# A change to a kernel

A Trainium2 kernel in raw Bass. Each change is traced through the code before it is run; then its result is given, and at the end why.

## The inputs

From the reference program:

~~~python
kernel_name = 'mk_gnn_preln_d4_gnn_r8_75f967'
~~~

The reference program's inputs, by name, type and shape:

~~~text
x: float32 [12500, 128]
src: int32 [200000]
dst: int32 [200000]
edge_attr_16: float32 [200000, 16]
edge_attr_6: float32 [200000, 6]
edge_type_8: int32 [200000]
L0_gnn_Wq: float32 [128, 128]
L0_gnn_bq: float32 [128]
L0_gnn_Wk: float32 [128, 128]
L0_gnn_bk: float32 [128]
L0_gnn_Wv: float32 [128, 128]
L0_gnn_bv: float32 [128]
L0_gnn_Ws: float32 [128, 128]
L0_gnn_bs: float32 [128]
L0_gnn_Wg: float32 [384, 1]
L0_gnn_bg: float32 [1]
L0_gnn_gamma: float32 [128]
L0_gnn_beta: float32 [128]
L0_gnn_alpha: float32 []
L1_gnn_weight: float32 [8, 128, 128]
L1_gnn_self_weight: float32 [128, 128]
L2_gnn_W_edge: float32 [16, 128]
L2_gnn_b_edge: float32 [128]
L2_gnn_W1: float32 [128, 256]
L2_gnn_b1: float32 [256]
L2_gnn_gamma: float32 [256]
L2_gnn_beta: float32 [256]
L2_gnn_W2: float32 [256, 128]
L2_gnn_b2: float32 [128]
L3_gnn_W: float32 [128, 128]
L3_gnn_b: float32 [128]
L3_gnn_We: float32 [6, 128]
L3_gnn_be: float32 [128]
~~~

## The kernel

This version passes the check below. Parts that the changes do not touch are left out, as marked.

~~~python
from contextlib import ExitStack
import numpy as np
import concourse.bass as bass
from concourse import mybir
from concourse.alu_op_type import AluOpType as ALU
P = 128
F = 128
N = 12500
E = 200000
R = 8
H = 4
D = F // H
D1 = D + 1
HD = H * D1
W = -(-N // P)
NP = W * P
ET = -(-E // P)
LAST = N - (W - 1) * P
GT = 4
RING = 8
NREC = 4
RG = 4
BT = RG * GT
TILES = -(-(ET * P + W * (P - 1)) // P)
GROUPS = -(-TILES // BT) * RG
NT = GROUPS * GT
BLOCKS = NT // BT
CH = 32
CHUNKS = -(-ET // CH)
MOVES = -(-ET // BT)
C7 = 7
G4 = 4
WIN4 = [(w, min(G4, W - w)) for w in range(0, W, G4)]
IDX, IDX8, LOC, TYP, ONE, ATT = range(6)
# ... lines 35 to 40 stand in the diff
AX = mybir.AxisListType.X
SIDES = ("dst", "src")
FAR = {"dst": "src", "src": "dst"}
COLS = {"dst": CD, "src": CS}
def wide(ap, n):
    return ap.unsqueeze(2).to_broadcast([ap.shape[0], ap.shape[1], n])
def over(ap, m):
    return ap.unsqueeze(1).to_broadcast([ap.shape[0], m, ap.shape[1]])
def row_of(ap):
    return ap.rearrange("(a n) -> a n", a=1)
def windows_of(e, win, first, n):
    return e.bass.values_load_multi_w_load_instructions(win[0:1, first:first + n], engines=[e.engine],
# ... lines 53 to 56 left out
def build_program(nc, a, out):
    ctx = ExitStack()
    with ctx:
        k = Kernel()
        k.nc, k.a, k.out = nc, a, out
        k.sem = lambda name: ctx.enter_context(nc.semaphore(name))
        k.sb = lambda name, shape, dt=F32: ctx.enter_context(nc.sbuf_tensor(name, shape, dt))
# ... lines 64 to 71 left out
        k.banks = ctx.enter_context(nc.psum_tensor("banks", [P, 8, 512], F32))
        k.psum = [k.banks[:, i, :] for i in range(8)]
        k.totals = k.banks[:, 0:2, :].rearrange("p b n -> p (b n)")[:, 0:(W + 1) * R].rearrange("p (w r) -> p w r", r=R)
        k.win = {"dst": k.sb("win_dst", [1, NT], I32), "src": k.sb("win_src", [1, NT], I32)}
        k.row_src = k.sb("row_src", [P, ET], I32)
        k.s_rec = [k.sem(f"s_rec{i}") for i in range(NREC)]
        k.rec_base = 0
        k.s_ring = [k.sem(f"s_ring{i}") for i in range(RING)]
        k.ring_base = 0
        k.s_store = [k.sem(f"s_store{i}") for i in range(4)]
        k.store_base = [0] * 4
        k.s_mark, k.s_product, k.s_sum = k.sem("s_mark"), k.sem("s_product"), k.sem("s_sum")
        k.s_weigh, k.s_flat, k.s_look, k.s_turn = (k.sem(f"s_{n}") for n in ("weigh", "flat", "look", "turn"))
        k.passes = k.relations = 0
        k.s_var, k.s_std, k.s_norm, k.s_h = (k.sem(f"s_{n}") for n in ("var", "std", "norm", "h"))
        k.s_chain = k.sem("s_chain")
        k.chain = 0
        k.norms = k.rows = 0
        constants(k)
        sort_edges(k)
        k.acc_flat = k.sb("acc", [P, (W + 1) * (F + 17)])
        part = lambda n: k.acc_flat[:, 0:(W + 1) * n].rearrange("p (w n) -> p w n", n=n)
        k.acc, k.acc17, k.acc7 = part(F), part(F + 17), part(F + 7)
# ... lines 95 to 99 left out
        attention_to_relation(k)
        relation_pass(k, "dst")
        relation_pass(k, "src")
        gine_tables(k)
        sum_pass(k, "src", k.acc17, 17)
        gine_end(k)
        sum_pass(k, "dst", k.acc7, 7)
        edge_conv_end(k)
def scratch(k, ctx, phase):
    return lambda name, shape, dt=F32: ctx.enter_context(k.nc.sbuf_tensor(f"{name}_{phase}", shape, dt))
def constants(k):
    k.col_i = k.sb("col_i", [P, P], I32)
# ... lines 112 to 121 stand in the diff
        e.memset(k.ident[:, :], 0.0).then_inc(s_made, 1)
        e.wait_ge(s_made, 3)
        e.affine_select(out=k.ident[:, :], in_=k.ident[:, :], compare_op=ALU.not_equal, fill=1.0, base=0,
# ... lines 125 to 139 stand in the diff
    for j in range(CHUNKS):
        yield "dst", j
        if j < first:
            continue
        for m in range(CHUNKS * (j - first) // span, CHUNKS * (j + 1 - first) // span):
            yield "src", m
        for w in range(done, W * (j + 1 - first) // span):
            yield "window", w
        done = W * (j + 1 - first) // span
def chunk(j):
    return j % 2, j * CH, min(CH, ET - j * CH)
def scattered(j):
    return 16 * sum(chunk(i)[2] for i in range(j % 2, j + 1, 2))
def sort_edges(k):
    a = k.a
    with ExitStack() as ctx:
        sb = scratch(k, ctx, "sort")
        typ_i = sb("typ_i", [P, ET], I32)
        typ = sb("typ", [P, ET])
        node = {s: sb(f"node_{s}", [P, ET], I32) for s in SIDES}
        idx8 = {s: sb(f"idx8_{s}", [P, ET], I32) for s in SIDES}
        loc = {s: sb(f"loc_{s}", [P, ET]) for s in SIDES}
        row = {"dst": sb("row_dst", [P, ET], I32), "src": k.row_src}
        tmp_i = sb("tmp_i", [P, ET], I32)
# ... lines 164 to 169 left out
        tiles_i = sb("tiles_i", [P, W], I32)
        tiles = sb("tiles", [P, W])
        ends = sb("ends", [P, W])
        base = sb("base", [P, W])
        end_col = sb("end_col", [W, 1])
        step_i = sb("step_i", [W, NT], I32)
        passed = sb("passed", [W, NT])
        blank = {s: sb(f"blank_{s}", [P, BT, COLS[s]]) for s in SIDES}
# ... lines 178 to 188 left out
        s_in, s_w4 = k.sem("s_in"), k.sem("s_w4")
        s_blank, s_fill, s_steps, s_staged1 = k.sem("s_blank"), {s: k.sem(f"s_fill_{s}") for s in SIDES}, k.sem("s_steps"), k.sem("s_stage_ones")
        s_rank, s_total, s_ends, s_passed = k.sem("s_rank"), k.sem("s_total"), k.sem("s_ends"), k.sem("s_passed")
        s_att = {s: [k.sem(f"s_att_{s}{i}") for i in range(2)] for s in SIDES}
        s_staged = {s: k.sem(f"s_staged_{s}") for s in SIDES}
        s_out = {s: [k.sem(f"s_out_{s}{i}") for i in range(2)] for s in SIDES}
        s_x = [k.sem(f"s_x{i}") for i in range(2)]
        s_ht, s_tr, s_mm, s_qv, s_kept = (k.sem(f"s_{n}") for n in ("ht", "tr", "mm", "qv", "kept"))
        s_kstore = [k.sem(f"s_kstore{i}") for i in range(4)]
# ... lines 198 to 202 left out
        at = {}
        chunks = W // C7
        def ranks(e):
# ... lines 206 to 208 left out
            for i, s in enumerate(SIDES):
                e.wait_ge(s_rank, n)
                e.tensor_scalar(tmp_i[:, :], node[s][:, :], 7, None, ALU.arith_shift_right).then_inc(s_rank, 1)
# ... lines 212 to 214 left out
                e.tensor_scalar(tmp_i[:, :], node[s][:, :], P - 1, None, ALU.bitwise_and).then_inc(s_rank, 1)
                e.wait_ge(s_rank, n + 3)
                e.tensor_copy(loc[s][:, :], tmp_i[:, :]).then_inc(s_rank, 1)
                e.scalar_tensor_tensor(out=idx8[s][:, :], in0=node[FAR[s]][:, :], scalar=float(R), in1=typ_i[:, :],
                                       op0=ALU.mult, op1=ALU.add).then_inc(s_rank, 1)
# ... lines 220 to 240 left out
                e.tensor_tensor(base[:, :], ends[:, :], tiles[:, :], ALU.subtract).then_inc(s_rank, 1)
                e.wait_ge(s_rank, n + 6)
                e.tensor_scalar(base[:, :], base[:, :], float(P), -1.0, ALU.mult, ALU.add).then_inc(s_rank, 1)
                e.wait_ge(s_rank, n + 7)
                e.tensor_tensor(base[:, :], base[:, :], pb[:, 0:W], ALU.add).then_inc(s_rank, 1)
                n += 8
                e.wait_ge(s_rank, n)
                for w in range(W):
# ... lines 249 to 253 left out
                    e.tensor_tensor_scan(rank[:, b, :], hit[:, b, :], hit[:, b, :], base[:, w:w + 1], ALU.add, ALU.bypass).then_inc(s_rank, 1)
# ... lines 255 to 264 left out
                e.scalar_tensor_tensor(out=row[s][:, :], in0=row[s][:, :], scalar=float(NT), in1=tmp_i[:, :],
                                       op0=ALU.mult, op1=ALU.add).then_inc(s_rank, 1)
# ... lines 267 to 275 left out
                for c in range(0, NT, 512):
                    m = min(512, NT - c)
                    e.wait_ge(s_passed, n - at["passed", s] + 1 + i * -(-NT // 512))
# ... lines 279 to 297 left out
        def tensor(e):
            for i, s in enumerate(SIDES):
                e.wait_ge(s_rank, at["count", s])
                e.matmul(pt[:, 0:W], k.ones[:, :], count[:, :], start=True, stop=True)
                e.matmul(pb[:, 0:W], k.before[:, :], count[:, :], start=True, stop=True).then_inc(s_total, 1)
                e.wait_ge(s_rank, at["row", s])
                e.transpose(pt[0:W, 0:P], ends[:, :], k.ident[:, :]).then_inc(s_ends, 1)
                for j, c in enumerate(range(0, NT, 512)):
                    m = min(512, NT - c)
                    e.wait_ge(s_rank, at["passed", s] + j)
                    e.matmul(ps[0:1, 0:m], k.ones[0:W, 0:1], passed[:, c:c + m], start=True, stop=True).then_inc(s_passed, 1)
            e.wait_ge(s_rank, at["windows", "src"])
            for w in range(W):
                b, s = w % 2, w % 4
                e.wait_ge(k.s_h, w + 1)
                if w >= 2:
                    e.wait_ge(s_ht, w - 1)
                e.transpose(k.psum[b][:, 0:P], h[:, b, :], k.ident[:, :]).then_inc(s_tr, 1)
                bank = k.psum[2 + s]
                if not w:
                    e.wait_ge(s_w4, 8 * 16)
                if w >= 4:
                    e.wait_ge(s_qv, w - 3)
                    e.wait_ge(s_kept, w - 3)
                e.wait_ge(s_ht, w + 1)
                e.matmul(bank[:, :], ht[:, b, :], w4[:, :, :].rearrange("p a f -> p (a f)"), start=True, stop=False)
                e.matmul(bank[:, :], k.ones[0:1, :], b4[:, :, :].rearrange("p a f -> p (a f)"), start=False, stop=True).then_inc(s_mm, 1)
        def staged(e, s, j):
            b, c, n = chunk(j)
            if j == 0:
                e.wait_ge(s_staged1, 2)
                e.wait_ge(s_rank, at["row", s])
# ... lines 330 to 337 left out
            e.copy(to[:, b, 0:n, ATT:], att[s][:, b, 0:n, :]).then_inc(s_staged[s], 1)
        def scalar(e):
            for kind, j in sort_steps():
# ... lines 341 to 350 left out
                e.activation(h[:, b, :], xin[:, c % 2, i, :], ACT.Relu, bias=moments[:, c % 2, i, 0:1],
                             scale=moments[:, c % 2, i, 1:2]).then_inc(k.s_h, 1)
# ... lines 353 to 355 left out
                e.copy(ht[:, b, :], k.psum[b][:, 0:P]).then_inc(s_ht, 1)
# ... lines 357 to 361 left out
                e.copy(kept[:, s, F:2 * F], bank[:, 3 * F:4 * F]).then_inc(s_kept, 1)
        def gpsimd(e):
            for i, s in enumerate(SIDES):
                e.memset(blank[s][:, :, :], 0.0).then_inc(s_blank, 1)
                e.wait_ge(s_blank, 2 * i + 1)
                e.memset(blank[s][:, :, LOC:LOC + 1], -1.0).then_inc(s_blank, 1)
            e.iota(step_i[:, :], [[1, NT]], base=0, channel_multiplier=0).then_inc(s_steps, 1)
# ... lines 369 to 383 left out
        def sync(e):
            e.dma_start(node["src"][:, :], a["src"].rearrange("(p t) -> p t", p=P)).then_inc(s_in, 16)
            e.dma_start(node["dst"][:, :], a["dst"].rearrange("(p t) -> p t", p=P)).then_inc(s_in, 16)
# ... lines 387 to 390 left out
            for i, s in enumerate(SIDES):
                e.wait_ge(s_blank, 2 * i + 2)
                for b in range(BLOCKS):
                    e.dma_start(k.rec[s][:, b * BT:(b + 1) * BT, :], blank[s][:, :, :]).then_inc(s_fill[s], 16)
# ... lines 395 to 428 left out
def normalize(k, e, x, stats, moments, n, c):
# ... lines 430 to 440 left out
    e.scalar_tensor_tensor(out=moments[:, 0:n, 0], in0=moments[:, 0:n, 0], scalar=-1.0, in1=moments[:, 0:n, 1],
                           op0=ALU.mult, op1=ALU.mult).then_inc(k.s_norm, 1)
# ... lines 443 to 445 left out
class Stream:
    def __init__(self, k, s, recs, far=None):
        self.k, self.rec, self.recs, self.far = k, k.rec[s], recs, far
        self.rec_base, self.ring_base = k.rec_base, k.ring_base
    def load(self, e, c):
        e.dma_start(self.recs[:, c % NREC, :, :], self.rec[:, c * BT:(c + 1) * BT, :]).then_inc(self.k.s_rec[c % NREC], 16)
    def loaded(self, g):
        c = g // RG
        return self.k.s_rec[c % NREC], self.rec_base + 16 * (c // NREC + 1)
    def gather(self, e, g, table, column):
        for t in range(GT):
            index = self.rows(g, column, column + 1)[:, t, :].bitcast(I32)
# ... lines 458 to 461 left out
    def rows(self, g, lo, hi):
        t = g % RG * GT
        return self.recs[:, g // RG % NREC, t:t + GT, lo:hi]
    def close(self):
        self.k.rec_base += 16 * (BLOCKS // NREC)
        if self.far is not None:
            self.k.ring_base += 16 * GT * (GROUPS // RING)
assert BLOCKS % NREC == 0 and GROUPS % RING == 0
def steps(leads):
    for step in range(-max(leads), GROUPS):
        yield [step + lead if 0 <= step + lead < GROUPS else None for lead in leads]
def attention_pass(k):
    keys, acc, col = k.x, k.sums, k.col
    top = k.sb("top", [P, W + 1, H])
    with ExitStack() as ctx:
        sb = scratch(k, ctx, "att")
        st = Stream(k, "dst", sb("recs", [P, NREC, BT, CD]), sb("far", [P, RING, GT, 2 * F]))
# ... lines 479 to 490 stand in the diff
        drop = sb("drop", [P, 4, GT, H])
        over_top = sb("over_top", [P, 2, GT * H])
        mix = sb("mix", [P, 2, GT, HD + R])
        mixed = [mix[:, b, :, 0:HD].rearrange("p t (h d) -> p t h d", h=H) for b in (0, 1)]
        away = sb("away", [P, GT, P], BF16)
        moved = sb("moved", [P, NREC, BT, CS])
        sums = [k.psum[t // 2][:, t % 2 * (HD + R):(t % 2 + 1) * (HD + R)] for t in range(GT)]
# ... lines 498 to 517 stand in the diff
                    e.wait_ge(s_sum, 2 * GT * (c - NREC + 1) * RG)
                st.load(e, c)
                if c < MOVES:
                    b, n = c % NREC, columns(c)
                    if c >= NREC:
                        e.wait_ge(s_placed[b], placed(c - NREC))
                    e.dma_start(moved[:, b, 0:n, :], k.raw_src[:, c * BT:c * BT + n, :]).then_inc(s_moved[b], 16)
            e.wait_ge(s_keys, 16)
        def gpsimd(e):
# ... lines 527 to 532 stand in the diff
                if g >= RING:
                    e.wait_ge(s_mix, g - RING + 1)
                st.gather(e, g, k.table_qv, IDX)
                c, first = g // RG, g % RG * GT
                if c >= MOVES:
                    continue
                b = c % NREC
                if first == 0:
                    e.wait_ge(s_moved[b], 16 * (c // NREC + 1))
                for i in range(first, min(first + GT, columns(c))):
                    t = c * BT + i
                    e.indirect_dma_start(out=flat_src, out_offset=bass.IndirectOffsetOnAxis(ap=k.row_src[:, t:t + 1], axis=0),
                                         in_=moved[:, b, i, :], in_offset=None).then_inc(s_placed[b], 16)
# ... lines 546 to 552 stand in the diff
                        e.wait_ge(s_hot, g5)
# ... lines 554 to 564 stand in the diff
                        e.wait_ge(s_product, g5 - 7)
                    e.activation(hot[:, g5 % 8, :, :], away[:, :, :], ACT.Relu, bias=k.ones[:, 0:1], scale=-1.0).then_inc(s_hot, 1)
                if g1 is not None:
                    e.wait_ge(s_hot, g1 + 1)
                    if g1 >= 2:
                        e.wait_ge(s_product, g1 - 1)
                    e.copy(hot_f[:, g1 % 2, :, :], hot[:, g1 % 8, :, :]).then_inc(s_widen, 1)
                    e.wait_ge(s_below, g1 + 1)
                    e.activation(mixed[g1 % 2][:, :, :, D], over_top[:, g1 % 2, :].rearrange("p (t h) -> p t h", t=GT),
                                 ACT.Exp).then_inc(s_weight, 1)
                    e.wait_ge(s_top, (GT + 2) * (g1 + 1))
                    e.activation(drop[:, g1 % 4, :, :], drop[:, g1 % 4, :, :], ACT.Exp).then_inc(s_fade, 1)
                if g5 is not None:
                    e.wait_ge(s_turn, g5 + 1)
# ... lines 579 to 603 stand in the diff
                    if g4 >= 1:
                        e.wait_ge(s_score, 4 * (g4 - 1) + 1)
                    for t in range(GT):
                        i = e.matmul(key_rows[:, t, :], hot_t[:, g4 % 4, t, :], keys[:, bass.ds(at[t], 1), :].rearrange("p a f -> p (a f)"),
                                     start=True, stop=True)
                    i.then_inc(s_key, 1)
                if g2 is not None:
                    spreads(g2, 0)
# ... lines 612 to 617 stand in the diff
                        i = e.matmul(top_rows[:, t * H:(t + 1) * H], hot_t[:, g1 % 4, t, :], new_top[:, g1 % 2, t, :], start=True, stop=True)
                    i.then_inc(s_top_row, 1)
                if g2 is not None:
                    spreads(g2, 1)
                if g5 is not None:
                    e.wait_ge(s_hot, g5 + 1)
                    if g5 >= 4:
# ... lines 625 to 633 stand in the diff
                    if g1 >= 1:
                        e.wait_ge(s_sum, 2 * GT * g1)
                    for t in range(GT):
                        i = e.matmul(sums[t], hot_f[:, g1 % 2, t, :], mix[:, g1 % 2, t, :], start=True, stop=True)
# ... lines 638 to 644 stand in the diff
                    e.wait_ge(s_reduce, 2 * (g + 1))
                    if g >= 2:
                        e.wait_ge(s_fade, g - 1)
                mine = top[:, bass.ds(at[g][t], 1), :].rearrange("p a h -> p (a h)")
                if g or t:
                    e.wait_ge(s_top, (GT + 2) * g + t)
                e.tensor_tensor(old_top[:, g % 2, t, :], mine, mine, ALU.max)
                e.tensor_tensor(mine, mine, tile_top[:, g % 2, t, :], ALU.max).then_inc(s_top, 1)
            def fade_sum(g, t):
                if t == 0:
                    at[g] = windows_of(e, win, g * GT, GT)
                    e.wait_ge(s_fade, g + 1)
                mine = acc[:, bass.ds(at[g][t], 1), 0:HD].rearrange("p a (h d) -> p (a h) d", h=H)
                if g or t:
                    e.wait_ge(s_sum, 2 * GT * g + 2 * t)
                e.tensor_tensor(mine, mine, wide(drop[:, g % 4, t, :], D1), ALU.mult).then_inc(s_sum, 1)
            def gather_up(g, t):
                if t == 0:
                    e.wait_ge(s_product, g + 1)
                mine = acc[:, bass.ds(at[g][t], 1), :].rearrange("p a c -> p (a c)")
                e.wait_ge(s_sum, 2 * GT * g + 2 * t + 1)
                e.tensor_tensor(mine, mine, sums[t], ALU.add).then_inc(s_sum, 1)
            def tile_tops(g, half):
                e.wait_ge(s_spread, 2 * g + half + 1)
                t = 2 * half
# ... lines 670 to 675 stand in the diff
                    fade_sum(g0, 0)
                if g1 is not None:
                    running_top(g1, 1)
                if g3 is not None:
                    e.wait_ge(s_score, 4 * g3 + 1)
                    e.tensor_reduce(score[:, g3 % 4, :], qk[:, :, :].rearrange("p t (h d) -> p (t h) d", h=H), AX, ALU.add).then_inc(s_score, 1)
                if g1 is not None:
                    running_top(g1, 2)
                if g0 is not None:
                    gather_up(g0, 0)
                if g1 is not None:
                    running_top(g1, 3)
                if g0 is not None:
                    fade_sum(g0, 1)
                if g1 is not None:
                    e.wait_ge(s_top, (GT + 2) * g1 + GT)
# ... lines 692 to 700 stand in the diff
                    e.wait_ge(s_top, (GT + 2) * g1 + GT + 1)
# ... lines 702 to 708 stand in the diff
                    e.wait_ge(s_top_row, g1 + 1)
                    e.tensor_tensor(over_top[:, g1 % 2, :], score[:, g1 % 4, :], top_rows, ALU.subtract).then_inc(s_below, 1)
                if g0 is not None:
                    gather_up(g0, 2)
                if g2 is not None:
                    tile_tops(g2, 0)
                if g0 is not None:
                    fade_sum(g0, 3)
                if g1 is not None:
                    if g1 >= 2:
                        e.wait_ge(s_product, g1 - 1)
                    e.tensor_tensor(mix[:, g1 % 2, :, HD:], over(col[:, 0:R], GT), st.rows(g1, TYP, TYP + 1).to_broadcast([P, GT, R]), ALU.is_equal)
                    e.wait_ge(s_weight, g1 + 1)
                    e.tensor_tensor(mixed[g1 % 2][:, :, :, 0:D], st.far[:, g1 % RING, :, F:2 * F].rearrange("p t (h d) -> p t h d", h=H),
                                    mixed[g1 % 2][:, :, :, D:D1].to_broadcast([P, GT, H, D]), ALU.mult).then_inc(s_mix, 1)
                if g0 is not None:
                    gather_up(g0, 3)
                if g2 is not None:
                    tile_tops(g2, 1)
                if g4 is not None:
                    e.wait_ge(s_key, g4 + 1)
                    e.wait_ge(*st.gathered(g4))
                    if g4 >= 1:
                        e.wait_ge(s_score, 4 * (g4 - 1) + 2)
                    e.tensor_tensor(qk[:, :, :], st.far[:, g4 % RING, :, 0:F], key_rows, ALU.mult).then_inc(s_score, 1)
# ... lines 734 to 739 left out
        st.close()
def count_edges(k):
    with ExitStack() as ctx:
        sb = scratch(k, ctx, "count")
        st = Stream(k, "src", sb("recs", [P, NREC, BT, CS]))
        zero = sb("zero", [P, 512], BF16)
        hot = sb("hot", [P, NREC, BT, P], BF16)
        kind = sb("kind", [P, NREC, BT, R], BF16)
        s_zero, s_marked, s_counted, s_total = (k.sem(f"s_c_{n}") for n in ("zero", "marked", "counted", "total"))
        def sync(e):
            for c in range(BLOCKS):
                if c >= NREC:
                    e.wait_ge(s_counted, c - NREC + 1)
                st.load(e, c)
        def vector(e):
            e.memset(zero[:, :], 0.0).then_inc(s_zero, 1)
            for c in range(BLOCKS):
                b = c % NREC
                e.wait_ge(*st.loaded(c * RG))
                if c >= NREC:
                    e.wait_ge(s_counted, c - NREC + 1)
# ... lines 761 to 766 left out
        def tensor(e):
            e.wait_ge(s_zero, 1)
            for i in range(2):
                e.matmul(k.psum[i], zero[:, 0:P], zero[:, :], start=True, stop=True)
            for c in range(BLOCKS):
                at = windows_of(e, k.win["src"], c * BT, BT)
                e.wait_ge(s_marked, 2 * (c + 1))
                for t in range(BT):
                    i = e.matmul(k.totals[:, bass.ds(at[t], 1), :].rearrange("p a r -> p (a r)"), hot[:, c % NREC, t, :],
                                 kind[:, c % NREC, t, :], start=False, stop=True, skip_group_check=True)
                i.then_inc(s_counted, 1)
# ... lines 778 to 782 left out
def attention_to_relation(k):
    a = k.a
    with ExitStack() as ctx:
        sb = scratch(k, ctx, "rel_tables")
# ... lines 787 to 801 left out
        s_par, s_rest, s_z, s_gate, s_used = (k.sem(f"s_r_{n}") for n in ("par", "rest", "z", "gate", "used"))
        s_skip = [k.sem(f"s_r_skip{i}") for i in range(2)]
        s_tr, s_ht, s_mm, s_lo, s_hi, s_own = (k.sem(f"s_r_{n}") for n in ("tr", "ht", "mm", "lo", "hi", "own"))
# ... lines 805 to 815 left out
        def attention_end(e):
            chained(e.tensor_tensor(w_skip[:, :], wg[:, 0, :], wg[:, 2, :], ALU.add))
            chained(e.tensor_tensor(w_agg[:, :], wg[:, 1, :], wg[:, 2, :], ALU.subtract))
            for c in range(chunks):
# ... lines 820 to 841 left out
                e.tensor_tensor(tmp[:, :, :], s, agg[:, :, :], ALU.subtract).then_inc(s_used, 1)
# ... lines 843 to 872 left out
        base = k.rows
        def vector(e):
# ... lines 875 to 886 left out
            def norm_rows(c):
                follow(e)
                if c >= 1:
                    e.wait_ge(k.s_h, base + (c - 1) * C7)
# ... lines 891 to 894 left out
            for w in range(W):
# ... lines 896 to 901 left out
                e.tensor_copy(xw[:, s, 0:4 * F], k.psum[2 + b]).then_inc(s_lo, 1)
                e.tensor_copy(k.acc[:, w, :], k.psum[6 + b][:, 0:F]).then_inc(s_own, 1)
                next(end, None)
            e.wait_ge(s_own, W)
            e.memset(k.acc[:, W, :], 0.0).then_inc(s_own, 1)
        def scalar(e):
            def gate(c):
                e.wait_ge(s_z, c + 1)
                e.activation(z[:, c % 2, :], z[:, c % 2, :], ACT.Sigmoid, bias=bg[:, :]).then_inc(s_gate, 1)
            def rows_of(w):
                (c, i), b = divmod(w, C7), w % 2
                if i == 0:
                    deviation(k, e, moments[:, c % 2, :, 1], turns["rows", c])
                    e.wait_ge(k.s_norm, turns["rows", c] + 1)
                if w >= 2:
                    e.wait_ge(s_tr, w - 1)
                e.activation(h[:, b, :], k.x[:, w, :], ACT.Relu, bias=moments[:, c % 2, i, 0:1],
                             scale=moments[:, c % 2, i, 1:2]).then_inc(k.s_h, 1)
            def turned(w):
# ... lines 921 to 923 left out
                e.copy(ht[:, w % 2, :], k.psum[w % 2][:, 0:P]).then_inc(s_ht, 1)
# ... lines 925 to 939 left out
            for w in range(W):
# ... lines 941 to 948 left out
                e.copy(xw[:, s, 4 * F:8 * F], k.psum[4 + b]).then_inc(s_hi, 1)
                ended(1)
        def tensor(e):
            def turn(w):
                e.wait_ge(k.s_h, base + w + 1)
                if w >= 2:
                    e.wait_ge(s_ht, w - 1)
                e.transpose(k.psum[w % 2][:, 0:P], h[:, w % 2, :], k.ident[:, :]).then_inc(s_tr, 1)
            turn(0)
            for w in range(W):
                b = w % 2
                if w + 1 < W:
                    turn(w + 1)
                if not w:
                    e.wait_ge(s_rest, 32)
                e.wait_ge(s_ht, w + 1)
                if w >= 2:
                    e.wait_ge(s_lo, w - 1)
                e.matmul(k.psum[2 + b], ht[:, b, :], wr[:, 0:4, :].rearrange("p r f -> p (r f)"), start=True, stop=True)
                if w >= 2:
                    e.wait_ge(s_hi, w - 1)
                e.matmul(k.psum[4 + b], ht[:, b, :], wr[:, 4:8, :].rearrange("p r f -> p (r f)"), start=True, stop=True)
                if w >= 2:
                    e.wait_ge(s_own, w - 1)
                e.matmul(k.psum[6 + b][:, 0:F], ht[:, b, :], ws[:, :], start=True, stop=True).then_inc(s_mm, 1)
        def sync(e):
            e.dma_start(k.x[:, 0:W, :], a["x"].rearrange("(w p) f -> p w f", p=P)).then_inc(s_par, 16)
            e.dma_start(wg[:, :, :].rearrange("p a f -> p (a f)"), a["L0_gnn_Wg"].rearrange("n a -> a n").to_broadcast([P, 3 * F])).then_inc(s_par, 16)
# ... lines 977 to 989 left out
            for w in range(W):
                e.wait_ge(s_lo, w + 1)
                e.wait_ge(s_hi, w + 1)
# ... lines 993 to 1006 left out
def relation_pass(k, side):
    with ExitStack() as ctx:
        sb = scratch(k, ctx, f"rel_{side}")
        st = Stream(k, side, sb("recs", [P, NREC, BT, COLS[side]]), sb("far", [P, RING, GT, F]))
        win, acc = k.win[side], k.acc
        hot = sb("hot", [P, 4, GT, P], BF16)
# ... lines 1013 to 1017 left out
        turned = [k.psum[i][:, 0:256].bitcast(BF16).rearrange("p (t n) -> p t n", t=GT) for i in (0, 1)]
# ... lines 1019 to 1021 left out
        def sync(e):
            for c in range(BLOCKS):
                if c >= NREC:
                    e.wait_ge(k.s_mark, p0 + (c - NREC + 1) * RG)
                    e.wait_ge(*st.gathered((c - NREC + 1) * RG - 1))
                st.load(e, c)
        def gpsimd(e):
            for g in range(GROUPS):
                if g % RG == 0:
                    e.wait_ge(*st.loaded(g))
# ... lines 1032 to 1040 left out
        def tensor(e):
            for g3, g2, g0 in steps((3, 2, 0)):
                if g0 is not None:
                    e.wait_ge(k.s_weigh, 3 * (q0 + g0 + 1))
                    e.wait_ge(*st.gathered(g0))
                    if g0 >= 4:
                        e.wait_ge(k.s_sum, GT * (p0 + g0 - 3))
                    for t in range(GT):
                        i = e.matmul(sums[g0 % 4][:, t, :], hot_s[:, g0 % 4, t, :], st.far[:, g0 % RING, t, :], start=True, stop=True)
                    i.then_inc(k.s_product, 1)
                if g2 is not None:
                    at = windows_of(e, win, g2 * GT, GT)
                    e.wait_ge(k.s_flat, q0 + g2 + 1)
                    if g2 >= 2:
                        e.wait_ge(k.s_weigh, 3 * (q0 + g2 - 2) + 1)
                    for t in range(GT):
                        i = e.matmul(shares[g2 % 2][:, t, :], hot_t[:, g2 % 4, t, :], k.inverse[:, bass.ds(at[t], 1), :].rearrange("p a r -> p (a r)"),
                                     start=True, stop=True)
                    i.then_inc(k.s_look, 1)
                if g3 is not None:
                    e.wait_ge(k.s_mark, p0 + g3 + 1)
                    if g3 >= 2:
                        e.wait_ge(k.s_flat, q0 + g3 - 1)
                    for t in range(GT):
                        i = e.transpose(turned[g3 % 2][:, t, :], hot[:, g3 % 4, t, :], k.ident_b[:, :])
                    i.then_inc(k.s_turn, 1)
        def vector(e):
            for g3, g1, g0 in steps((3, 1, 0)):
# ... lines 1069 to 1086 left out
                if g0 is not None:
                    at = windows_of(e, win, g0 * GT, GT)
# ... lines 1089 to 1107 left out
def gine_tables(k):
    with ExitStack() as ctx:
        sb = scratch(k, ctx, "gine_tables")
        h, stats, moments = sb("h", [P, 2, C7, F]), sb("stats", [P, 2, C7, 6]), sb("moments", [P, 2, C7, 2])
        s_add, s_copy, s_out = k.sem("s_g_add"), k.sem("s_g_copy"), [k.sem(f"s_g_out{i}") for i in range(2)]
        rows = k.table_h.rearrange("(w p) f -> p w f", p=P)
        chunks, norms, h0 = W // C7, k.norms, k.rows
        def vector(e):
            for c in range(chunks):
                mine = k.x[:, c * C7:(c + 1) * C7, :]
# ... lines 1118 to 1150 left out
def sum_pass(k, side, acc, extra):
    n_all = F + extra
    with ExitStack() as ctx:
        sb = scratch(k, ctx, f"sum_{side}")
        st = Stream(k, side, sb("recs", [P, NREC, BT, COLS[side]]), sb("far", [P, RING, GT, F]))
        hot = sb("hot", [P, RING, GT, P])
        win, p0 = k.win[side], k.passes * GROUPS
        def bank(g, t):
            at = t % 2 * n_all
# ... lines 1160 to 1172 left out
        def tensor(e):
            for g in range(GROUPS):
                e.wait_ge(k.s_mark, p0 + g + 1)
                e.wait_ge(*st.gathered(g))
                if g >= 4:
                    e.wait_ge(k.s_sum, GT * (p0 + g - 3))
                b = g % RING
                for t in range(GT):
                    e.matmul(bank(g, t)[:, 0:F], hot[:, b, t, :], st.far[:, b, t, :], start=True, stop=True)
                    i = e.matmul(bank(g, t)[:, F:n_all], hot[:, b, t, :], st.rows(g, ONE, ONE + extra)[:, t, :], start=True, stop=True)
                i.then_inc(k.s_product, 1)
        def vector(e):
            for g3, g0 in steps((3, 0)):
# ... lines 1186 to 1191 left out
                if g0 is not None:
                    at = windows_of(e, win, g0 * GT, GT)
# ... lines 1194 to 1207 left out
def gine_end(k):
    a = k.a
    with ExitStack() as ctx:
        sb = scratch(k, ctx, "gine_end")
# ... lines 1212 to 1226 left out
        rows = k.table_h.rearrange("(w p) f -> p w f", p=P)
# ... lines 1228 to 1258 left out
        def tensor(e):
            e.wait_ge(s_par, 8 * 16)
            for j, (w0, n) in enumerate(WIN4):
                b, m = j % 2, n * P
                if j >= 2:
                    e.wait_ge(s_et, j - 1)
                for i in range(n):
                    t = e.transpose(k.psum[b][0:17, i * P:(i + 1) * P], k.acc17[:, w0 + i, F:F + 17], k.ident[:, :])
                t.then_inc(s_etr, 1)
                if j >= 2:
                    e.wait_ge(s_aggt, j - 1)
                e.wait_ge(s_et, j + 1)
                for i in range(n):
                    e.matmul(k.psum[2 + b][:, i * P:(i + 1) * P], k.acc17[:, w0 + i, 0:F], k.ident[:, :], start=True, stop=False)
                    t = e.matmul(k.psum[2 + b][:, i * P:(i + 1) * P], wc[:, :], et[:, b, i * P:(i + 1) * P], start=False, stop=True)
                t.then_inc(s_agg, 1)
                e.wait_ge(s_aggt, j + 1)
                if j >= 2:
                    e.wait_ge(s_hid, 2 * (j - 1))
                for c in range(2):
                    t = e.matmul(k.psum[4 + 2 * b + c][:, 0:m], w1[:, c * F:(c + 1) * F], aggt[:, b, 0:m], start=True, stop=True)
                t.then_inc(s_hp, 1)
            for j, (w0, n) in enumerate(WIN4):
                b = j % 2
                e.wait_ge(s_warm, 2 * (j + 1))
                if j >= 2:
                    e.wait_ge(s_x, j - 1)
                for i in range(n):
                    for c in range(2):
                        e.matmul(k.psum[b][:, i * P:(i + 1) * P], warm[:, b, c, i * P:(i + 1) * P], w2[:, c, :], start=(c == 0), stop=False)
                    t = e.matmul(k.psum[b][:, i * P:(i + 1) * P], k.ones[0:1, :], b2[:, :], start=False, stop=True)
                t.then_inc(s_mlp, 1)
# ... lines 1291 to 1362 left out
def edge_conv_end(k):
    a = k.a
    with ExitStack() as ctx:
        sb = scratch(k, ctx, "conv_end")
# ... lines 1367 to 1369 left out
        rows = sb("rows", [P, 2, G4, F])
        s_par, s_bias, s_etr, s_et, s_agg, s_aggt, s_lin, s_sum = (k.sem(f"s_v_{n}") for n in ("par", "bias", "etr", "et", "agg", "aggt", "lin", "sum"))
# ... lines 1372 to 1383 left out
        def tensor(e):
            for j, (w0, n) in enumerate(WIN4):
                b = j % 2
                if j >= 2:
                    e.wait_ge(s_et, j - 1)
                for i in range(n):
                    t = e.transpose(k.psum[b][0:7, i * P:(i + 1) * P], k.acc7[:, w0 + i, F:F + 7], k.ident[:, :])
                t.then_inc(s_etr, 1)
                if j >= 2:
                    e.wait_ge(s_aggt, j - 1)
                for i in range(n):
                    t = e.transpose(k.psum[2 + b][:, i * P:(i + 1) * P], k.acc7[:, w0 + i, 0:F], k.ident[:, :])
                t.then_inc(s_agg, 1)
                if j == 0:
                    e.wait_ge(s_par, 4 * 16)
                    e.wait_ge(s_bias, 1)
                e.wait_ge(s_et, j + 1)
                e.wait_ge(s_aggt, j + 1)
                if j >= 2:
                    e.wait_ge(s_sum, j - 1)
                for i in range(n):
                    e.matmul(k.psum[4 + b][:, i * P:(i + 1) * P], aggt[:, b, i * P:(i + 1) * P], w3[:, :], start=True, stop=False)
                    t = e.matmul(k.psum[4 + b][:, i * P:(i + 1) * P], et[:, b, i * P:(i + 1) * P], wc[:, :], start=False, stop=True)
                t.then_inc(s_lin, 1)
# ... lines 1408 to 1453 left out
~~~

## The check

Each version is built for the chip and then run in the instruction-level simulator with its race detector on. The run must end, and the outputs must be finite and agree with the reference within bounds. A version can fail by a data race, a semaphore race, a deadlock, NaN or inf, wrong values, a read of memory that it has not written, or a refusal by the build. The simulator fills memory that was never written with NaN and refuses most reads of bytes that still belong to an earlier tile. The race detector takes semaphore waits and drains, with what follows from them, as order. Queue order serves between TensorE's matmuls and transposes, except in the row-tile case below; on another engine it does not order a compute instruction's write after an earlier compute instruction's read, whatever the distance. It also counts as data races, when nothing orders them, two engines on one PSUM bank and 32-partition quadrant, reads included; two matmuls from different row tiles of one tiling mode into one bank and quadrant; and two Pool instructions in which different Q7 cores both read or both write the same 16 partitions, the cores being counted from each operand's start partition. A wait on an engine's compute instruction covers its earlier compute instructions. Most reads of SBUF or PSUM bytes last written under another tensor's name are refused, padding included.

## Change 1, to the kernel above

~~~diff
--- before.py
+++ after.py
@@ -35,6 +35,9 @@
 CD = ATT + 6
 CS = ATT + 16
 NONE = -1.0e30
+FAR_OFF = 2.0 ** 100
+PK = 16
+PKG = GT * PK
 EPS = 1e-5
 F32, BF16, I32, I16 = mybir.dt.float32, mybir.dt.bfloat16, mybir.dt.int32, mybir.dt.int16
 ACT = mybir.ActivationFunctionType
@@ -112,10 +115,22 @@
     k.col = k.sb("col", [P, P])
     k.ident = k.sb("ident", [P, P])
     k.ident_b = k.sb("ident_b", [P, P], BF16)
-    k.none4 = k.sb("none4", [P, H, P], BF16)
     k.ones = k.sb("ones", [P, P])
     k.before = k.sb("before", [P, P])
-    s_made, s_cast = k.sem("s_made"), k.sem("s_cast")
+    k.pick_score = k.sb("pick_score", [PKG, GT, P], BF16)
+    k.pick_place = k.sb("pick_place", [PKG, GT, P], BF16)
+    k.of_head = k.sb("of_head", [PKG, H])
+    s_made, s_cast, s_turned = k.sem("s_made"), k.sem("s_cast"), k.sem("s_const_turned")
+    ctx = ExitStack()
+    sb = scratch(k, ctx, "const")
+    node_i = sb("node_i", [P, 1], I32)
+    node = sb("node", [P, 1])
+    square = sb("square", [P, 1])
+    high = sb("high", [P, 1], BF16)
+    picks = sb("picks", [P, 3, GT, GT, PK], BF16)
+    flat = [picks[:, i, :, :, :].rearrange("p a t c -> p (a t c)") for i in range(3)]
+    diagonal = PKG + PK
+    turned = [k.psum[i][:, 0:256].bitcast(BF16).rearrange("p (t n) -> p t n", t=GT) for i in range(3)]
     def gpsimd(e):
         e.iota(k.col_i[:, :], [[1, P]], base=0, channel_multiplier=0).then_inc(s_made, 1)
         e.memset(k.ones[:, :], 1.0).then_inc(s_made, 1)
@@ -125,15 +140,46 @@
                         pattern=[[-1, P]], channel_multiplier=1).then_inc(s_made, 1)
         e.affine_select(out=k.before[:, :], in_=k.ones[:, :], compare_op=ALU.is_ge, fill=0.0, base=-1,
                         pattern=[[1, P]], channel_multiplier=-1).then_inc(s_made, 1)
+        e.iota(node_i[:, :], [[0, 1]], base=0, channel_multiplier=1).then_inc(s_made, 1)
+        e.memset(picks[:, :, :, :, :], 0.0).then_inc(s_made, 1)
     def vector(e):
-        e.wait_ge(s_made, 5)
+        e.wait_ge(s_made, 7)
         e.tensor_copy(k.col[:, :], k.col_i[:, :]).then_inc(s_cast, 1)
         e.tensor_copy(k.ident_b[:, :], k.ident[:, :]).then_inc(s_cast, 1)
-        e.wait_ge(s_cast, 2)
-        e.tensor_scalar(k.none4[:, :, :], over(k.ident_b[:, :], H), NONE, None, ALU.mult).then_inc(s_cast, 1)
+        e.tensor_copy(node[:, :], node_i[:, :]).then_inc(s_cast, 1)
+        e.wait_ge(s_cast, 3)
+        e.tensor_tensor(square[:, :], node[:, :], node[:, :], ALU.mult).then_inc(s_cast, 1)
+        e.wait_ge(s_cast, 4)
+        e.tensor_copy(high[:, :], square[:, :]).then_inc(s_cast, 1)
+        e.wait_ge(s_cast, 5)
+        e.tensor_tensor(square[:, :], square[:, :], high[:, :], ALU.subtract).then_inc(s_cast, 1)
+        e.wait_ge(s_cast, 6)
+        for t in range(GT):
+            at = t * diagonal
+            e.memset(flat[0][:, at:at + 2 * H], 1.0)
+            e.tensor_scalar(flat[1][:, at + 8:at + 9], node[:, :], 2 * FAR_OFF, None, ALU.mult)
+            e.memset(flat[1][:, at + 9:at + 11], -FAR_OFF)
+            e.tensor_scalar(flat[1][:, at + 11:at + 12], high[:, :], -FAR_OFF, None, ALU.mult)
+            e.tensor_scalar(flat[1][:, at + 12:at + 13], square[:, :], -FAR_OFF, None, ALU.mult)
+        for h in range(H):
+            e.memset(picks[:, 2, h, :, h:h + 1], 1.0)
+            e.memset(picks[:, 2, h, :, H + h:H + h + 1], 1.0)
+        e.memset(picks[:, 2, :, :, 2 * H:], 1.0).then_inc(s_cast, 1)
+        e.wait_ge(s_turned, 3)
+        e.tensor_copy(k.pick_score[:, :, :], turned[0][0:PKG, :, :])
+        e.tensor_copy(k.pick_place[:, :, :], turned[1][0:PKG, :, :])
+        e.tensor_copy(k.of_head[:, :], turned[2][0:PKG, :, 0])
+    def tensor(e):
+        e.wait_ge(s_cast, 7)
+        for i in range(3):
+            for t in range(GT):
+                m = e.transpose(turned[i][0:PKG, t, :], flat[i][:, t * PKG:(t + 1) * PKG], k.ident_b[:, :])
+            m.then_inc(s_turned, 1)
     with k.nc.Block() as block:
         block.gpsimd(gpsimd)
         block.vector(vector)
+        block.tensor(tensor)
+    ctx.close()
 def sort_steps():
     first, done = CHUNKS * 3 // 10, 0
     span = CHUNKS - first
@@ -479,12 +525,12 @@
         win = k.win["dst"]
         hot = sb("hot", [P, 8, GT, P], BF16)
         hot_f = sb("hot_f", [P, 2, GT, P])
-        cold = sb("cold", [P, 2, GT, P], BF16)
         hot_t = sb("hot_t", [P, 4, GT, P])
         qk = sb("qk", [P, GT, F])
         score = sb("score", [P, 4, GT * H])
-        s_hi = sb("s_hi", [P, 2, GT * H], BF16)
-        s_lo = sb("s_lo", [P, 2, GT * H], BF16)
+        packed = sb("packed", [P, NREC, BT, PK], BF16)
+        square = sb("square", [P, 2, BT])
+        rows = sb("rows", [PKG, 2, H, P], BF16)
         tile_top = sb("tile_top", [P, 2, GT, H])
         old_top = sb("old_top", [P, 2, GT, H])
         new_top = sb("new_top", [P, 2, GT, H])
@@ -498,20 +544,26 @@
         key_rows = k.psum[2][:, :].rearrange("p (t f) -> p t f", t=GT)
         turned = k.psum[3][:, 0:256].bitcast(BF16).rearrange("p (t n) -> p t n", t=GT)
         top_rows = k.psum[3][:, 256:256 + GT * H]
+        packed_t = k.psum[3][0:PKG, 320:320 + P // 2].bitcast(BF16)
         spread = k.banks[:, 4:4 + GT, :]
         flat_src = k.rec["src"].rearrange("p t c -> (p t) c")
-        names = ("hot", "chill", "widen", "weight", "fade", "turned", "key", "spread", "top_row", "turn", "mixed_sum", "tops", "acc",
+        names = ("hot", "place", "pack_t", "rows", "widen", "weight", "fade", "turned", "key", "spread", "top_row", "turn", "mixed_sum", "tops", "acc",
                  "score", "below", "reduce", "mix", "away", "clear", "keys")
-        s_hot, s_chill, s_widen, s_weight, s_fade, s_flat, s_key, s_spread, s_top_row, s_turn, s_product, s_top, s_sum, \
+        s_hot, s_place, s_pack_t, s_rows, s_widen, s_weight, s_fade, s_flat, s_key, s_spread, s_top_row, s_turn, s_product, s_top, s_sum, \
             s_score, s_below, s_reduce, s_mix, s_away, s_clear, s_keys = (k.sem(f"s_a_{n}") for n in names)
         s_moved = [k.sem(f"s_moved{i}") for i in range(NREC)]
         s_placed = [k.sem(f"s_placed{i}") for i in range(NREC)]
+        def parts(g, lo, hi):
+            t = g % RG * GT
+            return packed[:, g // RG % NREC, t:t + GT, lo:hi]
         def columns(c):
             return min(BT, ET - c * BT)
+        def by_tile(ap):
+            return ap.rearrange("p (t h) -> p t h", t=GT)
         def placed(c):
             return 16 * sum(columns(i) for i in range(c % NREC, c + 1, NREC))
         def sync(e):
-            e.wait_ge(s_clear, 3)
+            e.wait_ge(s_clear, 4)
             e.dma_start(keys[:, 0:W, :], k.kept[:, :, 0:F]).then_inc(s_keys, 16)
             for c in range(BLOCKS):
                 if c >= NREC:
@@ -527,6 +579,7 @@
             e.memset(top[:, :, :], NONE).then_inc(s_clear, 1)
             e.memset(k.acc_flat[:, :], 0.0).then_inc(s_clear, 1)
             e.memset(keys[:, W, :], 0.0).then_inc(s_clear, 1)
+            e.memset(packed[:, :, :, 2 * H:], 1.0).then_inc(s_clear, 1)
             for g in range(GROUPS):
                 if g % RG == 0:
                     e.wait_ge(*st.loaded(g))
@@ -546,7 +599,17 @@
             for c in range(MOVES - NREC, MOVES):
                 e.wait_ge(s_placed[c % NREC], placed(c))
         def scalar(e):
+            e.wait_ge(s_clear, 4)
             for g5, g3, g1 in steps((5, 3, 1)):
+                if g5 is not None and g5 % RG == 0:
+                    c = g5 // RG
+                    e.wait_ge(*st.loaded(g5))
+                    if c >= 2:
+                        e.wait_ge(s_place, 3 * (c - 1))
+                    place = st.recs[:, c % NREC, :, LOC]
+                    e.copy(packed[:, c % NREC, :, 8], place)
+                    e.activation(square[:, c % 2, :], place, ACT.Square).then_inc(s_place, 1)
+                    e.activation(packed[:, c % NREC, :, 9], place, ACT.Square).then_inc(s_place, 1)
                 if g5 is not None:
                     e.wait_ge(*st.loaded(g5))
                     if g5 >= 1:
@@ -554,11 +617,6 @@
                     for t in range(GT):
                         i = e.activation(away[:, t, :], col[:, :], ACT.Abs, bias=st.rows(g5, LOC, LOC + 1)[:, t, :], scale=-1.0)
                     i.then_inc(s_away, 1)
-                if g3 is not None:
-                    e.wait_ge(s_hot, g3 + 1)
-                    if g3 >= 2:
-                        e.wait_ge(s_spread, 2 * (g3 - 1))
-                    e.activation(cold[:, g3 % 2, :, :], hot[:, g3 % 8, :, :], ACT.Copy, bias=1.0, scale=-1.0).then_inc(s_chill, 1)
                 if g5 is not None:
                     e.wait_ge(s_away, g5 + 1)
                     if g5 >= 8:
@@ -579,25 +637,26 @@
                     if g5 >= 4:
                         e.wait_ge(s_top_row, g5 - 3)
                     e.copy(hot_t[:, g5 % 4, :, :], turned).then_inc(s_flat, 1)
+                if g3 is not None:
+                    e.wait_ge(s_pack_t, g3 + 1)
+                    if g3 >= 2:
+                        e.wait_ge(s_spread, 2 * (g3 - 1))
+                    for h in range(H):
+                        i = e.activation(rows[:, g3 % 2, h, :], packed_t, ACT.Copy, scale=k.of_head[:, h:h + 1])
+                    i.then_inc(s_rows, 1)
         def tensor(e):
             e.wait_ge(s_keys, 16)
             def spreads(g, half):
-                b = g % 2
                 if half == 0:
-                    e.wait_ge(s_score, 4 * (g + 1))
-                    e.wait_ge(s_chill, g + 1)
+                    e.wait_ge(s_rows, g + 1)
                 if g >= 1:
                     e.wait_ge(s_reduce, 2 * (g - 1) + half + 1)
+                mine = rows[:, g % 2, :, :].rearrange("p h n -> p (h n)")
                 for t in (2 * half, 2 * half + 1):
-                    e.matmul(spread[:, t, :], cold[:, b, t, :], k.none4[:, :, :].rearrange("p h n -> p (h n)"),
-                             start=True, stop=False, skip_group_check=True)
-                    for h in range(H):
-                        c = t * H + h
-                        for s in (s_hi, s_lo):
-                            i = e.matmul(spread[:, t, h * P:(h + 1) * P], s[:, b, c:c + 1].to_broadcast([P, P]), k.ident_b[:, :],
-                                         start=False, stop=(h == H - 1 and s is s_lo), skip_group_check=True)
+                    e.matmul(spread[:, t, :], k.pick_place[:, t, :], mine, start=True, stop=False)
+                    i = e.matmul(spread[:, t, :], k.pick_score[:, t, :], mine, start=False, stop=True)
                 i.then_inc(s_spread, 1)
-            for g5, g4, g2, g1 in steps((5, 4, 2, 1)):
+            for g5, g4, g3, g2, g1 in steps((5, 4, 3, 2, 1)):
                 if g4 is not None:
                     at = windows_of(e, win, g4 * GT, GT)
                     e.wait_ge(s_flat, g4 + 1)
@@ -612,6 +671,7 @@
                 if g1 is not None:
                     e.wait_ge(s_top, (GT + 2) * g1 + GT + 1)
                     e.wait_ge(s_flat, min(g1 + 4, GROUPS))
+                    e.wait_ge(s_rows, min(g1 + 2, GROUPS))
                     if g1 >= 1:
                         e.wait_ge(s_below, g1)
                     for t in range(GT):
@@ -625,9 +685,19 @@
                         e.wait_ge(s_below, g5 - 3)
                     if g5 >= 1:
                         e.wait_ge(s_flat, g5)
+                    if g5 >= 3:
+                        e.wait_ge(s_rows, g5 - 2)
                     for t in range(GT):
                         i = e.transpose(turned[:, t, :], hot[:, g5 % 8, t, :], k.ident_b[:, :])
                     i.then_inc(s_turn, 1)
+                if g3 is not None:
+                    e.wait_ge(s_score, 4 * (g3 + 1))
+                    e.wait_ge(s_place, 3 * (g3 // RG + 1))
+                    if g3 >= 2:
+                        e.wait_ge(s_below, g3 - 1)
+                    if g3 >= 1:
+                        e.wait_ge(s_rows, g3)
+                    e.transpose(packed_t, parts(g3, 0, PK).rearrange("p t c -> p (t c)"), k.ident_b[:, :]).then_inc(s_pack_t, 1)
                 if g1 is not None:
                     e.wait_ge(s_mix, g1 + 1)
                     e.wait_ge(s_widen, g1 + 1)
@@ -638,7 +708,7 @@
                     i.then_inc(s_product, 1)
         def vector(e):
             at = {}
-            e.wait_ge(s_clear, 3)
+            e.wait_ge(s_clear, 4)
             def running_top(g, t):
                 if t == 0:
                     at[g] = windows_of(e, win, g * GT, GT)
@@ -670,6 +740,10 @@
                 e.tensor_reduce(tile_top[:, g % 2, t:t + 2, :].rearrange("p t h -> p (t h)"),
                                 spread[:, t:t + 2, :].rearrange("p t (h n) -> p (t h) n", h=H), AX, ALU.max).then_inc(s_reduce, 1)
             for g4, g3, g2, g1, g0 in steps((4, 3, 2, 1, 0)):
+                if g4 is not None and g4 % RG == 0:
+                    c = g4 // RG
+                    e.wait_ge(s_place, 3 * c + 2)
+                    e.tensor_tensor(packed[:, c % NREC, :, 10], square[:, c % 2, :], packed[:, c % NREC, :, 9], ALU.subtract).then_inc(s_place, 1)
                 if g1 is not None:
                     running_top(g1, 0)
                 if g0 is not None:
@@ -692,9 +766,7 @@
                     e.tensor_tensor(new_top[:, g1 % 2, :, :], old_top[:, g1 % 2, :, :], tile_top[:, g1 % 2, :, :], ALU.max).then_inc(s_top, 1)
                 if g3 is not None:
                     e.wait_ge(s_score, 4 * g3 + 2)
-                    if g3 >= 2:
-                        e.wait_ge(s_spread, 2 * (g3 - 1))
-                    e.tensor_copy(s_hi[:, g3 % 2, :], score[:, g3 % 4, :]).then_inc(s_score, 1)
+                    e.tensor_copy(parts(g3, 0, H), by_tile(score[:, g3 % 4, :])).then_inc(s_score, 1)
                 if g0 is not None:
                     gather_up(g0, 1)
                 if g1 is not None:
@@ -702,7 +774,7 @@
                     e.tensor_tensor(drop[:, g1 % 4, :, :], old_top[:, g1 % 2, :, :], new_top[:, g1 % 2, :, :], ALU.subtract).then_inc(s_top, 1)
                 if g3 is not None:
                     e.wait_ge(s_score, 4 * g3 + 3)
-                    e.tensor_tensor(s_lo[:, g3 % 2, :], score[:, g3 % 4, :], s_hi[:, g3 % 2, :], ALU.subtract).then_inc(s_score, 1)
+                    e.tensor_tensor(parts(g3, H, 2 * H), by_tile(score[:, g3 % 4, :]), parts(g3, 0, H), ALU.subtract).then_inc(s_score, 1)
                 if g0 is not None:
                     fade_sum(g0, 2)
                 if g1 is not None:
~~~

### Trace

1. Hunks in order.
 - Constants FAR_OFF, PK=16, PKG=64.
 - `constants`: `none4` goes. `pick_score`, `pick_place` and `of_head` come, with scratch `node_i`, `node`, `square`, `high`, `picks`, semaphore `s_const_turned`, and `turned` in PSUM banks 0..2.
 - Its bodies: `s_made` 5 to 7, `s_cast` to 7, a new tensor body.
 - `attention_pass` buffers: `cold`, `s_hi`, `s_lo` go; `packed`, `square`, `rows` come.
 - `packed_t` is placed in bank 3 at words 320..383, partitions 0..63; `s_chill` gives way to `s_place`, `s_pack_t`, `s_rows`; `s_clear` goes 3 to 4.
 - Scalar: place columns per block; the `cold` activation goes; the `rows` activations come.
 - Tensor: `spreads` rewritten, waits on `s_rows`, new transpose into `packed_t`.
 - Vector: column 10 of `packed`, and the score halves written into `packed`.

2. Constants. `s_made` gets iota 1, ones 2, ident 3, select 4, before 5, iota 6, memset 7, so the wait at 7 covers `picks`. `s_cast` gets three copies, square 4, high 5, low 6, picks 7; each dependent read has its wait. With `diagonal` = 80, `at` = 0, 80, 160, 240; the t=3 block starts at 3*64+48 = 240, in bounds for 256. The slices written by vector are disjoint. The transposes write bf16 into banks 0, 1, 2 at 256 words, and vector reads only after `s_turned` 3. `of_head` takes [64, 4] from column 0. Legal and initialised.

3. Names. The tuple holds 15 on its first line and 7 on its second, 22 in all; the targets are 15 (`s_hot` to `s_sum`) plus 7. Column order matches: `turned` goes to `s_flat`, `mixed_sum` to `s_product`. This closes.

4. First writes of `packed`. Pool memsets columns 8..15 and raises `s_clear` to 4; scalar and vector both wait for 4. Columns 8 and 9 come from scalar, 10 from vector, 0..3 and 4..7 from vector for the group being transposed. `parts(g3, 0, PK)` is [P, 4, 16], flattened to 64 columns, all written. No NaN from here.

5. Can `s_place` be met by the wrong increment? Block c adds 2 from scalar and 1 from vector. Scalar reaches block 1 at g5=4, a step after g3=1, where it waited `s_pack_t` 2. That transpose needed `s_place` 3, which then only vector's increment for block 0 could supply. In general scalar's block c comes after transpose 4c-3, which needed 3c. So 3c+2 and 3c+3 have one meaning each. The slot of block c-4 was last read by transpose 4c-13, also earlier. No semaphore race.

6. Deadlock? At step -5 scalar does place, away, hot for g5=0, then waits `s_turn` 1, which tensor gives at that step. At step -4 vector waits `s_place` 2 (present) and `s_key` 1 (tensor, same step). At step -3 vector raises `s_score` to 4 for g3=0, tensor's g3=0 transpose waits 4 and `s_place` 3, and scalar then waits `s_pack_t` 1 at the end of its step. `spreads(0, 0)` comes at step -2 with `s_rows` 1 given. For the last groups, `min(g1 + 2, GROUPS)` is attainable. No cycle is seen.

7. Ranges and operands. `packed_t` is [64, 128] bf16, in and out bf16 as a transpose needs. The scale is `of_head[:, h:h + 1]`, 64 partitions, matching. `spread[:, t, :]` is one bank, with `start=True` then `start=False`. Place terms: 2*n*l - l² - n², times 2^100, with squares split high and low; zero on the match, at most -2^100 elsewhere. The values look exact.

8. Bank 3 now serves three regions: `turned` (words 0..255), `top_rows` (256..271), `packed_t` (320..383). Any PE write there must be ordered against scalar's read of `turned`, scalar's read of `packed_t` and vector's read of `top_rows`. Take a middle step with g5=12, g3=10, g1=8.
 - `top_rows` write: waits `s_flat` 12 (group 11 copied), `s_rows` 10 (group 9 read), `s_below` 8. Covered.
 - `turned` write for 12: waits `s_below` 9, `s_flat` 12, `s_rows` 10. Covered.
 - `packed_t` write for 10: waits `s_score` 44, `s_place` 9, `s_below` 9, `s_rows` 10. There is no wait on `s_flat` 13.

9. Could another wait imply `s_flat` 13? Tensor has just issued the transposes that raise `s_turn` to 13. Scalar meets `e.wait_ge(s_turn, g5 + 1)` and runs `e.copy(hot_t[:, g5 % 4, :, :], turned).then_inc(s_flat, 1)`, reading bank 3 over all 128 partitions. Tensor's next block is the g3 one. `s_score` 44 comes from vector's low half for group 10, which follows its reduction and `s_key` 11, dependent on `s_flat` 11, not 13. `s_place` 9 belongs to block 2, written long before. `s_below` 9 is vector's over_top for group 8; it precedes even the turn. `s_rows` 10 is scalar's work of the previous step. Nothing leads back from the copy of group 12.

10. The other direction: does the copy wait for the `packed_t` transpose? Scalar waits `s_pack_t` 11 only after the copy. Before it stand `s_turn` 13 and `s_top_row` 9, both earlier than the transpose. So the copy and the transpose are unordered both ways. They share bank 3 in quadrants 0 and 1. The Trainium skill's PSUM page says a TensorE write and a ScalarE access to one bank and quadrant collide even at disjoint columns. The first instance is step -3: `turned` of group 2 read beside `packed_t` of group 0, where the `s_below` and `s_rows` waits do not even apply.

11. Other places: `rows` has two slots, and group g waits `s_spread` 2(g-1), both halves of g-2 read. Vector's halves rewrite a slot 16 groups later, behind `s_spread` waits. Both close.

12. Forecast: the unordered pair in bank 3 exists at every step that has both g5 and g3, whatever the timing, and the run reaches it before any output. Constants and earlier phases show no fault. A data race by PSUM bank conflict is expected.

Verdict before the run: it fails with a data race (chance of passing: 5 in 100).

### Result

The version failed with a data race.

~~~text
PsumBankConflict: PSUM bank conflict (core 0): Activation READ(banks) and the earlier PE WRITE(banks) both use PSUM bank 3, partitions 0-31, and nothing orders them: the earlier instruction is PE instruction #341 and engine Activation is only synchronized with PE instructions through #340.
Prior Instruction I-32231 :  PE Matmult wait:S[s_a_place]>=3 out=[dt.bfloat16@banks_set+3712:[[8192, 64], [1, 128]]] in=[dt.bfloat16@ident_b_set:[[128, 128], [1, 128]], dt.bfloat16@packed_att_set:[[1024, 128], [1, 64]]] start_tensor_calc=True stop_tensor_calc=True is_transpose=True tile_size=(128, 64) tile_position=(0, 0)  update:S[s_a_pack_t]++1
Current Instruction I-21263 : ACT TensorCopy wait:S[s_a_turn]>=3 out=[dt.float32@hot_t_att_set+1024:[[2048, 128], [1, 512]]] in=[dt.bfloat16@banks_set+3072:[[8192, 128], [1, 512]]]  update:S[s_a_turned]++1
~~~

## Trying a fix

Step 10 found it. PE #341, waiting on `s_a_place` 3, is the `packed_t` transpose of group 0; the Activation read waiting on `s_a_turn` 3 is the `hot_t` copy of group 2, ordered only through #340. The transpose must wait for `s_flat` 3.

~~~diff
--- before.py
+++ after.py
@@ -694,4 +694,5 @@
                     e.wait_ge(s_score, 4 * (g3 + 1))
                     e.wait_ge(s_place, 3 * (g3 // RG + 1))
+                    e.wait_ge(s_flat, min(g3 + 3, GROUPS))
                     if g3 >= 2:
                         e.wait_ge(s_below, g3 - 1)
~~~

With g5 = g3 + 2, the added count is g5 + 1, so each `packed_t` write follows the copy of `turned`; the cap serves the last two groups. The copy needs `s_turn` and `s_top_row`, both raised earlier in the tensor step, and scalar's preceding work needs nothing from this transpose, so no cycle arises. The opposite order already rests on `s_rows`, and `top_rows` on `s_below`. The remaining risk is a value fault or a conflict in unprinted lines. Chance of passing: 88 in 100.

The patched version passed the check.

The pass bears out the cause: with each `packed_t` transpose behind the `hot_t` copy, no conflict or deadlock was found in the simulator; the patched version was not run on a chip. The patch cures the fault. The `s_product` matmuls queued behind the transpose now come after that copy too. The new bf16 packing stays.

## Why change 1 failed

The deciding rule stands in the check and on the skill's PSUM page: accesses of two engines to one bank and quadrant must be kept apart, even at disjoint columns. Before the change, the next tensor write to bank 3 after the copy was `top_rows` or `turned`, both behind `s_flat` waits. By that page an overlap on a chip raises `PSUM_COLLISION` and colliding reads mostly get wrong data, so on a chip `hot_t` could come out wrong when the two overlap (not run).

The trace in hindsight. Steps 8 to 10 decided it and hold: step 8 found the missing `s_flat` wait, step 9 showed that the transpose's other waits do not imply it, and step 10 showed that no wait orders the two in the other direction either and named the first pair, the one reported.

To carry over. When a change adds a read or a write to a PSUM bank already in use, check it against every other engine's access to that bank and quadrant, in both directions, even where the columns are disjoint.
